# Message-passing GNN layer with pre-layernorm and residual: on-chip bucketing of edges by source node, node projections, pipelined edge MLP with segment sum, and node MLP, written with explicit semaphores on five engines

A Trainium2 kernel in raw Bass, reviewed for correctness before it was run.

## The reference

~~~python
import numpy as np
import jax
import jax.numpy as jnp
def _softmax(x, axis=-1):
    return jax.nn.softmax(x, axis=axis)
def _gelu(x):
    return jax.nn.gelu(x, approximate=True)
def _silu(x):
    return jax.nn.silu(x)
def _sigmoid(x):
    return jax.nn.sigmoid(x)
def _layernorm(x, axis=-1, eps=1e-05):
    m = jnp.mean(x, axis=axis, keepdims=True)
    v = jnp.var(x, axis=axis, keepdims=True)
    return (x - m) / jnp.sqrt(v + eps)
def _scatter_add(tgt, idx, src, axis=0):
    return tgt.at[idx].add(src)
def _segment_sum(src, seg, n):
    return jax.ops.segment_sum(src, seg, n)
kernel_name = 'mk_gnn_preln_d1_gnn_r8_98e71b'
def setup_inputs(seed: int=0):
    np.random.seed(seed)
    _w = jnp.asarray
    def _rec_inputs():
        import jax
        import jax.numpy as jnp
        _gk = jax.random.key(seed)
        x = -0.0005121 + 1.001 * jax.random.normal(jax.random.fold_in(_gk, 1), (12500, 64), jnp.float32)
        _s = jax.random.randint(jax.random.fold_in(_gk, 2), (100000,), 0, 12500, jnp.int32)
        _d = jax.random.randint(jax.random.fold_in(_gk, 3), (100000,), 0, 12500, jnp.int32)
        _loop = jnp.arange(12500, dtype=jnp.int32)
        src = jnp.concatenate([_s, _d, _loop])
        dst = jnp.concatenate([_d, _s, _loop])
        _o = jnp.argsort(dst, stable=True)
        src = src[_o]
        dst = dst[_o]
        edge_weight1 = jax.random.uniform(jax.random.fold_in(_gk, 12), (212500, 1), jnp.float32, 0.0, 0.999999)
        return (x, src, dst, edge_weight1)
    x, src, dst, edge_weight1 = _rec_inputs()
    def _L0_gnn_setup():
        import jax, jax.numpy as jnp
        import numpy as np
        N_NODES = 6250
        N_EDGES = 100000
        NODE_NF = 64
        HIDDEN_NF = 128
        def _linear_params(key, fan_in, fan_out):
            kw, kb = jax.random.split(key)
            bound = 1.0 / np.sqrt(fan_in)
            W = jax.random.uniform(kw, (fan_in, fan_out), minval=-bound, maxval=bound, dtype=jnp.float32)
            b = jax.random.uniform(kb, (fan_out,), minval=-bound, maxval=bound, dtype=jnp.float32)
            return (W, b)
        key = jax.random.key(seed)
        ks = jax.random.split(key, 8)
        h = jax.random.normal(ks[0], (N_NODES, NODE_NF), dtype=jnp.float32)
        row = jax.random.randint(ks[1], (N_EDGES,), 0, N_NODES)
        col = jax.random.randint(ks[2], (N_EDGES,), 0, N_NODES)
        dist = jax.random.uniform(ks[3], (N_EDGES, 1), dtype=jnp.float32)
        eW1, eb1 = _linear_params(ks[4], 2 * NODE_NF + 1, HIDDEN_NF)
        eW2, eb2 = _linear_params(ks[5], HIDDEN_NF, HIDDEN_NF)
        nW1, nb1 = _linear_params(ks[6], HIDDEN_NF + NODE_NF, HIDDEN_NF)
        nW2, nb2 = _linear_params(ks[7], HIDDEN_NF, NODE_NF)
        return {'h': h, 'row': row, 'col': col, 'dist': dist, 'eW1': eW1, 'eb1': eb1, 'eW2': eW2, 'eb2': eb2, 'nW1': nW1, 'nb1': nb1, 'nW2': nW2, 'nb2': nb2}
    _L0_gnn_all = _L0_gnn_setup()
    _L0_gnn_in = {k: v for k, v in _L0_gnn_all.items() if k in ('eW1', 'eb1', 'eW2', 'eb2', 'nW1', 'nb1', 'nW2', 'nb2')}
    del _L0_gnn_all
    return {'x': x, 'src': src, 'dst': dst, 'edge_weight1': edge_weight1, 'L0_gnn_eW1': _L0_gnn_in['eW1'], 'L0_gnn_eb1': _L0_gnn_in['eb1'], 'L0_gnn_eW2': _L0_gnn_in['eW2'], 'L0_gnn_eb2': _L0_gnn_in['eb2'], 'L0_gnn_nW1': _L0_gnn_in['nW1'], 'L0_gnn_nb1': _L0_gnn_in['nb1'], 'L0_gnn_nW2': _L0_gnn_in['nW2'], 'L0_gnn_nb2': _L0_gnn_in['nb2']}
def reference(x, src, dst, edge_weight1, L0_gnn_eW1, L0_gnn_eb1, L0_gnn_eW2, L0_gnn_eb2, L0_gnn_nW1, L0_gnn_nb1, L0_gnn_nW2, L0_gnn_nb2):
    import jax
    import jax.numpy as jnp
    def _L0_gnn_ref(h, row, col, dist, eW1, eb1, eW2, eb2, nW1, nb1, nW2, nb2):
        import jax, jax.numpy as jnp
        import numpy as np
        N_NODES = 6250
        N_EDGES = 100000
        NODE_NF = 64
        HIDDEN_NF = 128
        def _linear_params(key, fan_in, fan_out):
            kw, kb = jax.random.split(key)
            bound = 1.0 / np.sqrt(fan_in)
            W = jax.random.uniform(kw, (fan_in, fan_out), minval=-bound, maxval=bound, dtype=jnp.float32)
            b = jax.random.uniform(kb, (fan_out,), minval=-bound, maxval=bound, dtype=jnp.float32)
            return (W, b)
        edge_in = jnp.concatenate([h[row], h[col], dist], axis=1)
        e = jax.nn.silu(edge_in @ eW1 + eb1)
        e = jax.nn.silu(e @ eW2 + eb2)
        agg = jax.ops.segment_sum(e, row, num_segments=h.shape[0])
        node_in = jnp.concatenate([h, agg], axis=1)
        out = jax.nn.silu(node_in @ nW1 + nb1) @ nW2 + nb2
        return out
    h = jnp.maximum(_layernorm(x, axis=-1), 0.0)
    x = x + _L0_gnn_ref(h, src, dst, edge_weight1, L0_gnn_eW1, L0_gnn_eb1, L0_gnn_eW2, L0_gnn_eb2, L0_gnn_nW1, L0_gnn_nb1, L0_gnn_nW2, L0_gnn_nb2)
    return x
_drawn_inputs = setup_inputs
def setup_inputs(seed=0):
    import zlib
    import numpy as np
    out = dict(_drawn_inputs(seed))
    spreads = {}
    factors = {'edge_weight1': 43.543, 'L0_gnn_eb1': 2.706, 'L0_gnn_nb1': 4.602}
    for name, (base, spread) in spreads.items():
        noise = np.random.default_rng([zlib.crc32(name.encode()), seed]).standard_normal(out[name].shape)
        drawn = base * np.exp(spread * noise) if base else spread * noise
        out[name] = jnp.asarray(drawn.astype(out[name].dtype))
    for name, factor in factors.items():
        out[name] = (out[name] * factor).astype(out[name].dtype)
    return out
~~~

## The kernel

A first version; none has passed the check yet.

The kernel bins the 212,500 edges by 128-node source block with one-hot matmuls. It computes each edge's slot by prefix sums and scatters 16-byte edge records to DRAM, so that every 128-edge tile touches one node block only. Layernorm, ReLU and the two halves of the first edge layer are computed once per node: the source half stays in SBUF as three bf16 terms and the destination half goes to DRAM for gathering. A four-deep software pipeline then runs gather, edge MLP and one-hot segment sum over 440 groups of four tiles, and a final pass applies the node MLP and the residual.

~~~python
import concourse.bass as bass
from concourse import mybir
from contextlib import ExitStack
N, NF, HF = 12500, 64, 128
E = 212500
P = 128
NB = (N + P - 1) // P
NPAD = NB * P
LAST = N - (NB - 1) * P
NBIN = NB + 1
C = 1664
LASTC = E - (P - 1) * C
GC = 4
U = 4
NG = 440
NT = NG * U
ROWS = (NG + 1) * U * P
EPS = 1e-5
def ge(eng, sem, val):
    if not isinstance(val, int) or val > 0:
        eng.wait_ge(sem, val)
def gnn(nc, x, src, dst, ew, eW1, eb1, eW2, eb2, nW1, nb1, nW2, nb2, out):
    fp32, bf16, i32 = mybir.dt.float32, mybir.dt.bfloat16, mybir.dt.int32
    ALU, ACT, AX = mybir.AluOpType, mybir.ActivationFunctionType, mybir.AxisListType
    ds = bass.ds
    rec_d = nc.dram_tensor("rec_d", (ROWS, 4), i32).ap()
    q_d = nc.dram_tensor("q_d", (NPAD, HF), fp32).ap()
    hT_d = nc.dram_tensor("hT_d", (NF, NPAD), fp32).ap()
    with ExitStack() as ctx:
        def sb(name, shape, dt):
            return ctx.enter_context(nc.sbuf_tensor(name, shape, dt))
        def sem(name):
            return ctx.enter_context(nc.semaphore(name))
        iof = sb("iof", [P, P], fp32)
        iob = sb("iob", [P, P], bf16)
        pidx = sb("pidx", [P, 1], fp32)
        identf = sb("identf", [P, P], fp32)
        identb = sb("identb", [P, P], bf16)
        ones = sb("ones", [P, P], bf16)
        onef = sb("onef", [1, 1], fp32)
        Lm = sb("Lm", [P, P], bf16)
        zb = sb("zb", [P, GC * NBIN], bf16)
        W1ab = sb("W1ab", [NF, 2, HF], fp32)
        c_bc = sb("c_bc", [P, HF], fp32)
        b2_bc = sb("b2_bc", [P, HF], fp32)
        b2s = sb("b2s", [P, 3, HF], bf16)
        b2r = sb("b2r", [P, HF], fp32)
        msk = sb("msk", [P, 3], fp32)
        B2 = sb("B2", [P, U, HF], bf16)
        W2 = sb("W2", [HF, HF], fp32)
        eb1c = sb("eb1c", [HF, 1], fp32)
        nb1c = sb("nb1c", [HF, 1], fp32)
        nW1a = sb("nW1a", [NF, HF], fp32)
        nW1b = sb("nW1b", [HF, HF], fp32)
        nW2s = sb("nW2s", [HF, NF], fp32)
        nb2_bc = sb("nb2_bc", [P, NF], fp32)
        P3 = sb("P3", [P, NB * 3 * HF], bf16)
        BIG = sb("BIG", [P, NPAD], fp32)
        AGG = BIG
        def part(a, n):
            return BIG[:, a:a + n]
        REC = part(0, 4 * C).bitcast(i32).rearrange("p (c w) -> p c w", w=4)
        SRC = part(4 * C, C).bitcast(i32)
        DST = part(5 * C, C).bitcast(i32)
        IDX = part(6 * C, C).bitcast(i32)
        TWv = P3[:, 0:2 * C].bitcast(fp32)
        BT = sb("BT", [1, NT], i32)
        BK = sb("BK", [P, C], bf16)
        OH = [sb(f"OH{j}", [P, GC, NBIN], bf16) for j in range(2)]
        TT = [sb(f"TT{j}", [P, GC, NBIN], fp32) for j in range(2)]
        BASE = [sb(f"BASE{j}", [P, NBIN], fp32) for j in range(2)]
        cnt = [sb(f"cnt{j}", [P, NB], fp32) for j in range(2)]
        cnti = sb("cnti", [P, NB], i32)
        ccol = sb("ccol", [P, 1], fp32)
        posf = [sb(f"posf{j}", [P, GC], fp32) for j in range(2)]
        posi = sb("posi", [P, 2 * GC], i32)
        qa = sb("qa", [P, 2 * GC], i32)
        qb = sb("qb", [P, 2 * GC], i32)
        CB = 7
        NCH = NB // CB
        XC = [sb(f"XC{j}", [P, CB, NF], fp32) for j in range(2)]
        XM = sb("XM", [P, CB, NF], fp32)
        SQ = sb("SQ", [P, CB, NF], fp32)
        H = [sb(f"H{j}", [P, CB, NF], fp32) for j in range(2)]
        st = sb("st", [P, 4, CB], fp32)
        HT = [sb(f"HT{j}", [NF, CB * P], fp32) for j in range(2)]
        QS = [sb(f"QS{j}", [P, CB, HF], fp32) for j in range(2)]
        RS = [sb(f"RS{j}", [P, HF], fp32) for j in range(2)]
        RB = [sb(f"RB{k}", [P, U, 4], i32) for k in range(4)]
        G = [sb(f"G{k}", [P, HF], fp32) for k in range(4 * U)]
        OHb = [sb(f"OHb{k}", [P, U, P], bf16) for k in range(4)]
        OHf = [sb(f"OHf{k}", [P, U, P], fp32) for k in range(4)]
        OHT = [sb(f"OHT{k}", [P, U * P], bf16) for k in range(2)]
        E1 = [sb(f"E1{k}", [HF, U * P], fp32) for k in range(2)]
        E2 = [sb(f"E2{k}", [P, U * HF], fp32) for k in range(2)]
        INI = OHf[0][:, :, :].rearrange("p a b -> p (a b)").bitcast(i32)[:, 0:504]
        IOT = OHf[1]
        MT = OHb[1]
        FX = [XC[j][:, 0:4, :] for j in range(2)]
        FO = [H[j][:, 0:4, :] for j in range(2)]
        banks = [ctx.enter_context(nc.psum_tensor(f"bk{i}", [P, 512], fp32)) for i in range(8)]
        TPb = [banks[k][:, :].bitcast(bf16)[:, 0:512] for k in range(2)]
        names = ("cst io w ms ed edc o1 f1 hist hs cc ccc m mb bt o2 p2 d2 c2 pos a "
                 "xm sq h t1 ht pq p1 r1 p2c p3 qc fin htd qd ini scat0 scat1 scat2 scat3 "
                 "oh st ad tp z1 z2 ap oT of e1 e2 zero var rt hd fz fu fo fd outs one").split()
        s = {n: sem("s_" + n) for n in names}
        s_x = [sem(f"s_x{j}") for j in range(2)]
        s_hq = [sem(f"s_hq{j}") for j in range(2)]
        s_rec = [sem(f"s_rec{k}") for k in range(4)]
        s_g = [sem(f"s_g{k}") for k in range(4 * U)]
        s_fx = [sem(f"s_fx{k}") for k in range(2)]
        s_fh = [sem(f"s_fh{k}") for k in range(2)]
        s_os = [sem(f"s_os{k}") for k in range(2)]
        s_v = sem("s_v")
        NW = 12
        block = ctx.enter_context(nc.Block())
        NI = C // (2 * GC)
        nchunk = [min(4, NB - 4 * q) for q in range((NB + 3) // 4)]
        full = (P - 1) * C
        def stage_out(e, q):
            e.wait_ge(s["ht"], 2 * (q + 1))
            e.dma_start(hT_d[:, q * CB * P:(q + 1) * CB * P], HT[q % 2][:, :]).then_inc(s_hq[q % 2], 16)
            e.wait_ge(s["qc"], CB * (q + 1))
            e.dma_start(q_d[q * CB * P:(q + 1) * CB * P, :].rearrange("(b p) f -> p b f", p=P),
                        QS[q % 2][:, :, :]).then_inc(s_hq[q % 2], 16)
        def store(e, q):
            nb = nchunk[q]
            e.wait_ge(s["fo"], q + 1)
            rows = out[q * 512:min(N, q * 512 + nb * P), :]
            k = rows.shape[0] // P
            e.dma_start(rows[0:k * P, :].rearrange("(b p) f -> p b f", p=P), FO[q % 2][:, 0:k, :])\
             .then_inc(s_os[q % 2], 16)
            if k < nb:
                e.dma_start(rows[k * P:, :], FO[q % 2][0:LAST, k, :]).then_inc(s_os[q % 2], 16)
        @block.sync
        def _(e):
            e.wait_ge(s["ms"], 3)
            for t, a in ((SRC, src), (DST, dst)):
                e.dma_start(t[0:P - 1, :], a[0:full].rearrange("(p c) -> p c", c=C)).then_inc(s["ed"], 16)
                e.dma_start(t[P - 1:P, 0:LASTC], a[full:E].rearrange("(p c) -> p c", c=LASTC)).then_inc(s["ed"], 16)
            e.wait_ge(s["ini"], 1)
            for k in range(14):
                e.dma_start(rec_d.rearrange("(a p r) w -> a p (r w)", a=14, p=P)[k], INI).then_inc(s["zero"], 16)
            for t, a in ((W1ab[:, 0, :], eW1[0:NF, :]), (W1ab[:, 1, :], eW1[NF:2 * NF, :]),
                         (c_bc[:, :], eW1[2 * NF:2 * NF + 1, :].broadcast_to([P, HF])),
                         (b2_bc[:, :], eb2.rearrange("(a n) -> a n", a=1).broadcast_to([P, HF])),
                         (W2[:, :], eW2), (eb1c[:, :], eb1.rearrange("(n a) -> n a", a=1)),
                         (nb1c[:, :], nb1.rearrange("(n a) -> n a", a=1)),
                         (nW1a[:, :], nW1[0:NF, :]), (nW1b[:, :], nW1[NF:NF + HF, :]), (nW2s[:, :], nW2),
                         (nb2_bc[:, :], nb2.rearrange("(a n) -> a n", a=1).broadcast_to([P, NF]))):
                e.dma_start(t, a).then_inc(s["w"], 16)
            def load_x(t, c0, nb, sm):
                rows = x[c0 * P:min(N, (c0 + nb) * P), :]
                k = rows.shape[0] // P
                e.dma_start(t[:, 0:k, :], rows[0:k * P, :].rearrange("(b p) f -> p b f", p=P)).then_inc(sm, 16)
                if k < nb:
                    e.dma_start(t[0:LAST, k, :], rows[k * P:, :]).then_inc(sm, 16)
            for q in range(NCH):
                ge(e, s["xm"], q - 1)
                if q == NCH - 1:
                    e.wait_ge(s["ms"], 4)
                load_x(XC[q % 2], q * CB, CB, s_x[q % 2])
                if q:
                    stage_out(e, q - 1)
            stage_out(e, NCH - 1)
            for k in range(4):
                e.wait_ge(s[f"scat{k}"], 16 * (C // 4))
            rg = rec_d.rearrange("(g p u) w -> p g (u w)", p=P, u=U)
            def load_rec(i, k):
                g = i * 4 + k
                ge(e, s["st"], g - 3)
                ge(e, s["oh"], g - 3)
                e.dma_start(RB[k][:, :, :].rearrange("p u w -> p (u w)"),
                            rg[:, ds(g, 1), :].rearrange("p a w -> p (a w)")).then_inc(s_rec[k], 16)
            for k in range(4):
                load_rec(0, k)
            with e.Fori(1, NG // 4) as i:
                for k in range(4):
                    load_rec(i, k)
            for q, nb in enumerate(nchunk):
                ge(e, s["fo"], q - 1)
                ge(e, s["fz"], q - 1)
                if q == 0:
                    e.wait_ge(s_hq[0], 32 * (NCH // 2))
                    e.wait_ge(s_hq[1], 32 * (NCH // 2))
                    e.wait_ge(s["xm"], NCH)
                    e.wait_ge(s["h"], NCH)
                e.dma_start(HT[q % 2][:, 0:nb * P], hT_d[:, q * 512:q * 512 + nb * P]).then_inc(s_fh[q % 2], 16)
                load_x(FX[q % 2], q * 4, nb, s_fx[q % 2])
                if q:
                    store(e, q - 1)
            store(e, len(nchunk) - 1)
            for j in range(2):
                n = sum(16 * (1 + (4 * q + nchunk[q] == NB)) for q in range(j, len(nchunk), 2))
                e.wait_ge(s_os[j], n)
        @block.gpsimd
        def _(e):
            e.memset(SRC, NB * P).then_inc(s["ms"], 1)
            e.memset(DST, 0).then_inc(s["ms"], 1)
            e.memset(TWv, 0.0).then_inc(s["ms"], 1)
            e.iota(iof[:, :], pattern=[[1, P]], base=0, channel_multiplier=0,
                   allow_small_or_imprecise_dtypes=True).then_inc(s["io"], 1)
            e.iota(pidx[:, :], pattern=[[0, 1]], base=0, channel_multiplier=1,
                   allow_small_or_imprecise_dtypes=True).then_inc(s["io"], 1)
            e.memset(ones[:, :], 1.0).then_inc(s["io"], 1)
            e.memset(zb[:, :], 0.0).then_inc(s["io"], 1)
            e.memset(onef[:, :], 1.0).then_inc(s["io"], 1)
            iv = INI.rearrange("p (r w) -> p r w", w=4)
            e.memset(INI, 0).then_inc(s["cst"], 1)
            e.wait_ge(s["cst"], 1)
            e.memset(iv.bitcast(fp32)[:, :, 0:1], -1.0).then_inc(s["ini"], 1)
            e.iota(IOT[:, :, :].rearrange("p a b -> p (a b)")[:, 0:440], pattern=[[1, 440]], base=0,
                   channel_multiplier=0, allow_small_or_imprecise_dtypes=True).then_inc(s["io"], 1)
            e.wait_ge(s["zero"], 16 * 14)
            for c in range(C):
                if c % (2 * GC) == 0:
                    e.wait_ge(s["pos"], c // (2 * GC) + 1)
                e.indirect_dma_start(rec_d, bass.IndirectOffsetOnAxis(ap=IDX[:, c:c + 1], axis=0),
                                     REC[:, c, :], None).then_inc(s[f"scat{c % 4}"], 16)
            e.wait_ge(s_hq[0], 32 * (NCH // 2))
            e.wait_ge(s_hq[1], 32 * (NCH // 2))
            def gather(i, k):
                g = i * 4 + k
                for u in range(U):
                    if u == 0:
                        ge(e, s["z1"], g - 3)
                        e.wait_ge(s_rec[k], i * 16 + 16)
                    e.wait_ge(s["ini"], 1)
                    e.indirect_dma_start(G[k * U + u][:, :], None, q_d,
                                         bass.IndirectOffsetOnAxis(ap=RB[k][:, u, 1:2], axis=0))\
                     .then_inc(s_g[k * U + u], 16)
            for k in range(4):
                gather(0, k)
            with e.Fori(1, NG // 4) as i:
                for k in range(4):
                    gather(i, k)
        @block.vector
        def _(e):
            own = [0]
            def link(ins):
                own[0] += 1
                ins.then_inc(s_v, 1)
                e.wait_ge(s_v, own[0])
            e.wait_ge(s["io"], 5)
            link(e.tensor_copy(iob[:, :], iof[:, :]))
            e.tensor_scalar(identf[:, :], iof[:, :], pidx[:, :], None, ALU.is_equal)
            e.tensor_scalar(identb[:, :], iof[:, :], pidx[:, :], None, ALU.is_equal)
            link(e.tensor_scalar(Lm[:, :], iof[:, :], pidx[:, :], None, ALU.is_gt))
            e.wait_ge(s["ed"], 64)
            e.wait_ge(s["edc"], 32)
            link(e.tensor_single_scalar(IDX, SRC, 7, op=ALU.arith_shift_right))
            link(e.tensor_copy(BK[:, :], IDX))
            link(e.tensor_single_scalar(IDX, SRC, 127, op=ALU.bitwise_and))
            e.tensor_copy(REC[:, :, 0:1].bitcast(fp32), IDX.rearrange("p (c w) -> p c w", w=1))
            e.tensor_copy(REC[:, :, 1:2], DST.rearrange("p (c w) -> p c w", w=1))
            link(e.tensor_copy(REC[:, :, 2:3].bitcast(fp32), TWv.rearrange("p (c w) -> p c w", w=1)))
            link(e.memset(REC[:, :, 3:4], 0))
            link(e.memset(SQ[:, :, :], 0.0))
            iota_b = iob[:, 0:NBIN].rearrange("p (a w) -> p a w", a=1).broadcast_to([P, GC, NBIN])
            def onehot(j, g):
                bk = BK[:, ds(g * GC, GC)].rearrange("p (c w) -> p c w", w=1).broadcast_to([P, GC, NBIN])
                return e.tensor_tensor(OH[j][:, :, :], iota_b, bk, ALU.is_equal)
            with e.Fori(0, NI) as i:
                for j in range(2):
                    e.wait_ge(s["f1"], i * 2 + (j + 1))
                    onehot(j, i * 2 + j).then_inc(s["o1"], 1)
            e.wait_ge(s["hist"], 1)
            link(e.tensor_reduce(cnt[0][:, :],
                                 banks[0][:, 0:GC * NBIN].rearrange("p (j w) -> p w j", j=GC)[:, 0:NB, :],
                                 axis=AX.X, op=ALU.add))
            link(e.tensor_scalar(cnti[:, :], cnt[0][:, :], float(P - 1), None, ALU.add))
            link(e.tensor_single_scalar(cnti[:, :], cnti[:, :], 7, op=ALU.arith_shift_right))
            link(e.tensor_copy(cnt[0][:, :], cnti[:, :]))
            a, b, d = 0, 1, 1
            while d < NB:
                e.tensor_copy(cnt[b][:, 0:d], cnt[a][:, 0:d])
                link(e.tensor_tensor(cnt[b][:, d:NB], cnt[a][:, d:NB], cnt[a][:, 0:NB - d], ALU.add))
                a, b, d = b, a, 2 * d
            e.memset(BASE[0][:, 0:1], 0.0)
            e.memset(BASE[0][:, NB:NBIN], float(NT * P))
            link(e.tensor_scalar(BASE[0][:, 1:NB], cnt[a][:, 0:NB - 1], float(P), None, ALU.mult))
            e.sem_inc(s["hs"], 1)
            v0 = own[0]
            NV = 15
            with e.Fori(0, NI) as i:
                n = [0]
                def lk(ins):
                    n[0] += 1
                    ins.then_inc(s_v, 1)
                def at(k):
                    e.wait_ge(s_v, i * NV + (v0 + k))
                for j in range(2):
                    e.wait_ge(s["p2"], i * 2 + (j + 1))
                    onehot(j, i * 2 + j).then_inc(s["o2"], 1)
                for j in range(2):
                    g = i * 2 + j
                    e.wait_ge(s["p2"], g + 3)
                    bs = BASE[j][:, :].rearrange("p (a w) -> p a w", a=1).broadcast_to([P, GC, NBIN])
                    ps = banks[1 + j][:, 0:GC * NBIN].rearrange("p (c w) -> p c w", c=GC)
                    lk(e.tensor_tensor(TT[j][:, :, :], ps, bs, ALU.add))
                    e.wait_ge(s["o2"], g + 1)
                    at(n[0])
                    lk(e.tensor_tensor(TT[j][:, :, :], TT[j][:, :, :], OH[j][:, :, :], ALU.mult))
                    lk(e.tensor_tensor(BASE[1 - j][:, :], banks[3 + j][:, 0:NBIN], BASE[j][:, :], ALU.add))
                    at(n[0])
                    e.sem_inc(s["d2"], 1)
                    lk(e.tensor_reduce(posf[j][:, :], TT[j][:, :, :], axis=AX.X, op=ALU.add))
                    at(n[0])
                    lk(e.tensor_copy(posi[:, j * GC:(j + 1) * GC], posf[j][:, :]))
                at(n[0])
                lk(e.tensor_single_scalar(qa[:, :], posi[:, :], 0x7FFFFE00, op=ALU.bitwise_and))
                lk(e.tensor_scalar(qb[:, :], posi[:, :], 127, 2, ALU.bitwise_and, ALU.logical_shift_left))
                at(n[0])
                lk(e.tensor_tensor(qa[:, :], qa[:, :], qb[:, :], ALU.bitwise_or))
                at(n[0])
                lk(e.tensor_scalar(qb[:, :], posi[:, :], 7, 3, ALU.arith_shift_right, ALU.bitwise_and))
                at(n[0])
                lk(e.tensor_tensor(IDX[:, ds(i * (2 * GC), 2 * GC)], qa[:, :], qb[:, :], ALU.bitwise_or))
                at(n[0])
                e.sem_inc(s["pos"], 1)
                assert n[0] == NV
            own[0] += NV * NI
            e.wait_ge(s["cc"], 1)
            link(e.tensor_copy(ccol[0:NB, :], banks[0][0:NB, 0:1]))
            e.wait_ge(s["io"], 6)
            for k in range(4):
                ge(e, s["mb"], k)
                link(e.tensor_scalar(ccol[0:NB, :], ccol[0:NB, :], -440.0 if k else 0.0, None, ALU.add))
                e.tensor_scalar(MT[0:NB, :, :].rearrange("p a b -> p (a b)")[:, 0:440],
                                IOT[0:NB, :, :].rearrange("p a b -> p (a b)")[:, 0:440],
                                ccol[0:NB, :], None, ALU.is_ge).then_inc(s["m"], 1)
                e.wait_ge(s["mb"], k + 1)
                link(e.tensor_scalar(BT[0:1, k * 440:(k + 1) * 440], banks[0][0:1, 0:440],
                                     float(NB - 1), float(HF), ALU.min, ALU.mult))
            e.wait_ge(s["w"], 16 * 11)
            cur = b2_bc
            for q in range(3):
                e.tensor_scalar(msk[:, q:q + 1], pidx[:, :], float(q), None, ALU.is_equal)
                link(e.tensor_copy(b2s[:, q, :], cur[:, :]))
                if q < 2:
                    link(e.tensor_tensor(b2r[:, :], cur[:, :], b2s[:, q, :], ALU.subtract))
                    cur = b2r
            for q in range(3):
                link(e.tensor_scalar(b2s[:, q, :], b2s[:, q, :], msk[:, q:q + 1], None, ALU.mult))
            link(e.tensor_tensor(b2s[:, 0, :], b2s[:, 0, :], b2s[:, 1, :], ALU.add))
            link(e.tensor_tensor(b2s[:, 0, :], b2s[:, 0, :], b2s[:, 2, :], ALU.add))
            link(e.tensor_copy(B2[:, :, :], b2s[:, 0:1, :].broadcast_to([P, U, HF])))
            def bc(t):
                return t.rearrange("p (b f) -> p b f", f=1).broadcast_to([P, CB, NF])
            for q in range(NCH):
                X = XC[q % 2]
                nx = sum(16 * (1 + (r == NCH - 1)) for r in range(q % 2, q + 1, 2))
                e.wait_ge(s_x[q % 2], nx)
                link(e.tensor_reduce(st[:, 0, :], X[:, :, :], axis=AX.X, op=ALU.add))
                link(e.tensor_scalar(st[:, 1, :], st[:, 0, :], 1.0 / NF, None, ALU.mult))
                link(e.tensor_tensor(XM[:, :, :], X[:, :, :], bc(st[:, 1, :]), ALU.subtract))
                e.sem_inc(s["xm"], 1)
                if q == NCH - 3:
                    e.memset(X[:, CB - 1, :], 0.0).then_inc(s["ms"], 1)
                link(e.tensor_tensor(SQ[:, :, :], XM[:, :, :], XM[:, :, :], ALU.mult))
                link(e.tensor_reduce(st[:, 2, :], SQ[:, :, :], axis=AX.X, op=ALU.add))
                e.tensor_scalar(st[:, 2, :], st[:, 2, :], 1.0 / NF, EPS, ALU.mult, ALU.add).then_inc(s["var"], 1)
                e.wait_ge(s["rt"], q + 1)
                link(e.reciprocal(st[:, 3, :], st[:, 3, :]))
                link(e.tensor_tensor(XM[:, :, :], XM[:, :, :], bc(st[:, 3, :]), ALU.mult))
                ge(e, s["t1"], q - 1)
                e.tensor_scalar(H[q % 2][:, :, :], XM[:, :, :], 0.0, None, ALU.max).then_inc(s["h"], 1)
                for b in range(CB):
                    B = q * CB + b
                    e.wait_ge(s["p1"], B + 1)
                    o = 3 * HF * B
                    pq = banks[4 + B % 2]
                    e.tensor_tensor(RS[B % 2][:, :], pq[:, 0:HF], P3[:, o:o + HF], ALU.subtract).then_inc(s["r1"], 1)
                    e.wait_ge(s["p2c"], B + 1)
                    e.tensor_tensor(P3[:, o + 2 * HF:o + 3 * HF], RS[B % 2][:, :],
                                    P3[:, o + HF:o + 2 * HF], ALU.subtract).then_inc(s["p3"], 1)
            for k in range(4):
                e.wait_ge(s[f"scat{k}"], 16 * (C // 4))
            e.memset(AGG[:, :], 0.0).then_inc(s["ad"], 1)
            def build(i, k):
                g = i * 4 + k
                e.wait_ge(s_rec[k], i * 16 + 16)
                ge(e, s["tp"], g - 3)
                ge(e, s["of"], g - 3)
                for u in range(U):
                    ins = e.tensor_scalar(OHb[k][:, u, :], iob[:, :], RB[k][:, u, 0:1].bitcast(fp32),
                                          None, ALU.is_equal)
                ins.then_inc(s["oh"], 1)
                for u in range(U):
                    e.wait_ge(s_g[k * U + u], i * 16 + 16)
                    ins = e.scalar_tensor_tensor(out=G[k * U + u][:, :], in0=c_bc[:, :],
                                                 scalar=RB[k][:, u, 2:3].bitcast(fp32),
                                                 in1=G[k * U + u][:, :], op0=ALU.mult, op1=ALU.add)
                ins.then_inc(s["st"], 1)
            def add(g, k):
                e.wait_ge(s["ap"], g + 1)
                for u in range(U):
                    v = e.value_load(BT[0:1, ds(g * U + u, 1)], min_val=0, max_val=(NB - 1) * P)
                    e.wait_ge(s["ad"], g * U + (u + 1))
                    e.tensor_tensor(AGG[:, ds(v, P)], banks[6 + k % 2][:, u * P:(u + 1) * P],
                                    AGG[:, ds(v, P)], ALU.add).then_inc(s["ad"], 1)
            for k in range(4):
                build(0, k)
                if k >= 2:
                    add(k - 2, k - 2)
            with e.Fori(1, NG // 4) as i:
                for k in range(4):
                    build(i, k)
                    add(i * 4 + (k - 2), k % 4)
            for g in (NG - 2, NG - 1):
                add(g, g % 4)
            for q, nb in enumerate(nchunk):
                nx = sum(16 * (1 + (4 * r + nchunk[r] == NB)) for r in range(q % 2, q + 1, 2))
                e.wait_ge(s_fx[q % 2], nx)
                if q >= 2:
                    e.wait_ge(s_os[q % 2], 16 * (q // 2))
                nbb = nb2_bc[:, :].rearrange("p (a f) -> p a f", a=1).broadcast_to([P, nb, NF])
                link(e.tensor_tensor(XM[:, 0:nb, :], FX[q % 2][:, 0:nb, :], nbb, ALU.add))
                e.wait_ge(s["fu"], q + 1)
                e.tensor_tensor(FO[q % 2][:, 0:nb, :],
                                banks[2 + q % 2][:, 0:nb * NF].rearrange("p (b f) -> p b f", f=NF),
                                XM[:, 0:nb, :], ALU.add).then_inc(s["fo"], 1)
                link(e.memset(st[:, 0, 0:1], 0.0))
        @block.tensor
        def _(e):
            e.wait_ge(s["io"], 5)
            hp = banks[0][:, 0:GC * NBIN]
            e.matmul(hp, ones[:, :], zb[:, :], start=True, stop=False).then_inc(s["f1"], 2)
            with e.Fori(0, NI) as i:
                for j in range(2):
                    e.wait_ge(s["o1"], i * 2 + (j + 1))
                    e.matmul(hp, ones[:, :], OH[j][:, :, :].rearrange("p a b -> p (a b)"),
                             start=False, stop=False).then_inc(s["f1"], 1)
            e.matmul(hp, ones[:, :], zb[:, :], start=False, stop=True).then_inc(s["hist"], 1)
            e.sem_inc(s["p2"], 2)
            e.sem_inc(s["d2"], 2)
            W = NBIN
            with e.Fori(0, NI) as i:
                for j in range(2):
                    oh = OH[j][:, :, :].rearrange("p a b -> p (a b)")
                    e.wait_ge(s["o2"], i * 2 + (j + 1))
                    e.wait_ge(s["d2"], i * 2 + (j + 1))
                    ps, tot = banks[1 + j], banks[3 + j]
                    for c in range(GC):
                        e.matmul(tot[:, 0:W], ones[:, :], oh[:, c * W:(c + 1) * W], start=(c == 0), stop=(c == GC - 1))
                    e.matmul(ps[:, 0:GC * W], Lm[:, :], oh, start=True, stop=False)
                    for c in range(1, GC):
                        last = e.matmul(ps[:, c * W:GC * W], ones[:, :], oh[:, 0:(GC - c) * W],
                                        start=False, stop=(c == GC - 1))
                    last.then_inc(s["p2"], 1)
            e.wait_ge(s["hs"], 1)
            e.matmul(banks[0][0:NB, 0:1], cnt[1][0:1, :], onef[:, :], start=True, stop=True).then_inc(s["cc"], 1)
            for k in range(4):
                e.wait_ge(s["m"], k + 1)
                e.matmul(banks[0][0:1, 0:440], ones[0:NB, 0:1],
                         MT[0:NB, :, :].rearrange("p a b -> p (a b)")[:, 0:440],
                         start=True, stop=True).then_inc(s["mb"], 1)
            e.wait_ge(s["w"], 16 * 11)
            for q in range(NCH):
                e.wait_ge(s["h"], q + 1)
                for hb in range(2):
                    ge(e, s["ht"], 2 * q - 1 + hb)
                    bs = range(4 * hb, min(CB, 4 * hb + 4))
                    for b in bs:
                        last = e.matmul(banks[6 + hb][0:NF, (b - 4 * hb) * P:(b - 4 * hb + 1) * P],
                                        H[q % 2][:, b, :], identf[:, :], start=True, stop=True)
                    last.then_inc(s["t1"] if hb else s["hd"], 1)
                e.wait_ge(s["ht"], 2 * (q + 1))
                for b in range(CB):
                    B = q * CB + b
                    ge(e, s["r1"], B - 1)
                    ge(e, s["qc"], B - 1)
                    e.matmul(banks[4 + B % 2][:, 0:2 * HF], HT[q % 2][:, b * P:(b + 1) * P],
                             W1ab[:, :, :].rearrange("p a b -> p (a b)"), start=True, stop=True).then_inc(s["pq"], 1)
            def mA(g, k):
                e.wait_ge(s["oh"], g + 1)
                ge(e, s["oT"], g - 1)
                tp = TPb[k % 2]
                for u in range(U):
                    last = e.transpose(tp[:, u * P:(u + 1) * P], OHb[k][:, u, :], identb[:, :])
                last.then_inc(s["tp"], 1)
            def mB(g, k):
                e.wait_ge(s["oT"], g + 1)
                e.wait_ge(s["st"], g + 1)
                ge(e, s["e1"], g - 1)
                for u in range(U):
                    z = banks[2 + k % 2][:, u * P:(u + 1) * P]
                    v = e.value_load(BT[0:1, ds(g * U + u, 1)], min_val=0, max_val=(NB - 1) * P)
                    e.matmul(z, G[k * U + u][:, :], identf[:, :], start=True, stop=False)
                    for q in range(3):
                        last = e.matmul(z, P3[:, ds(v * 3 + q * HF, HF)], OHT[k % 2][:, u * P:(u + 1) * P],
                                        start=False, stop=(q == 2))
                last.then_inc(s["z1"], 1)
            def mC(g, k):
                e.wait_ge(s["e1"], g + 1)
                ge(e, s["e2"], g - 1)
                z = banks[4 + k % 2]
                e.matmul(z[:, :], ones[:, :], B2[:, :, :].rearrange("p a b -> p (a b)"), start=True, stop=False)
                for u in range(U):
                    last = e.matmul(z[:, u * HF:(u + 1) * HF], E1[k % 2][:, u * P:(u + 1) * P], W2[:, :],
                                    start=False, stop=(u == U - 1))
                last.then_inc(s["z2"], 1)
            def mD(g, k):
                e.wait_ge(s["e2"], g + 1)
                e.wait_ge(s["of"], g + 1)
                ge(e, s["ad"], (g - 1) * U + 1)
                for u in range(U):
                    last = e.matmul(banks[6 + k % 2][:, u * P:(u + 1) * P], E2[k % 2][:, u * HF:(u + 1) * HF],
                                    OHf[k][:, u, :], start=True, stop=True)
                last.then_inc(s["ap"], 1)
            e.wait_ge(s["p3"], NB)
            e.wait_ge(s["qc"], NB)
            for k in range(4):
                mA(k, k)
                if k >= 2:
                    mD(k - 2, k - 2)
                if k >= 1:
                    mC(k - 1, k - 1)
                mB(k, k)
            with e.Fori(1, NG // 4) as i:
                for k in range(4):
                    g = i * 4 + k
                    mA(g, k)
                    mD(i * 4 + (k - 2), (k - 2) % 4)
                    mC(i * 4 + (k - 1), (k - 1) % 4)
                    mB(g, k)
            mD(NG - 2, (NG - 2) % 4)
            mC(NG - 1, (NG - 1) % 4)
            mD(NG - 1, (NG - 1) % 4)
            e.wait_ge(s["ad"], NT + 1)
            for q in range(len(nchunk) + 1):
                if q < len(nchunk):
                    nb = nchunk[q]
                    e.wait_ge(s_fh[q % 2], 16 * (q // 2 + 1))
                    ge(e, s["fd"], q - 1)
                    z = banks[q % 2][:, 0:nb * P]
                    e.matmul(z, nW1b[:, :], AGG[:, q * 512:q * 512 + nb * P], start=True, stop=False)
                    e.matmul(z, nW1a[:, :], HT[q % 2][:, 0:nb * P], start=False, stop=True).then_inc(s["fz"], 1)
                if q:
                    r = q - 1
                    e.wait_ge(s["fd"], r + 1)
                    ge(e, s["fo"], r - 1)
                    for b in range(nchunk[r]):
                        last = e.matmul(banks[2 + r % 2][:, b * NF:(b + 1) * NF], E1[r % 2][:, b * P:(b + 1) * P],
                                        nW2s[:, :], start=True, stop=True)
                    last.then_inc(s["fu"], 1)
        @block.scalar
        def _(e):
            e.wait_ge(s["ms"], 3)
            ewf = ew.rearrange("n a -> (n a)")
            e.dma_start(TWv[0:P - 1, :], ewf[0:full].rearrange("(p c) -> p c", c=C)).then_inc(s["edc"], 16)
            e.dma_start(TWv[P - 1:P, 0:LASTC], ewf[full:E].rearrange("(p c) -> p c", c=LASTC)).then_inc(s["edc"], 16)
            for q in range(NCH):
                e.wait_ge(s["var"], q + 1)
                e.activation(st[:, 3, :], st[:, 2, :], ACT.Sqrt).then_inc(s["rt"], 1)
                if q >= 2:
                    e.wait_ge(s_hq[q % 2], 32 * (q // 2))
                for hb in range(2):
                    e.wait_ge(s["t1"] if hb else s["hd"], q + 1)
                    n = (4 - hb) * P
                    e.activation(HT[q % 2][:, hb * 512:hb * 512 + n], banks[6 + hb][0:NF, 0:n],
                                 ACT.Copy).then_inc(s["ht"], 1)
                for b in range(CB):
                    B = q * CB + b
                    o = 3 * HF * B
                    e.wait_ge(s["pq"], B + 1)
                    pq = banks[4 + B % 2]
                    e.activation(P3[:, o:o + HF], pq[:, 0:HF], ACT.Copy).then_inc(s["p1"], 1)
                    e.activation(QS[q % 2][:, b, :], pq[:, HF:2 * HF], ACT.Copy).then_inc(s["qc"], 1)
                    e.wait_ge(s["r1"], B + 1)
                    e.activation(P3[:, o + HF:o + 2 * HF], RS[B % 2][:, :], ACT.Copy).then_inc(s["p2c"], 1)
            def tcopy(g, k):
                e.wait_ge(s["tp"], g + 1)
                ge(e, s["z1"], g - 1)
                e.activation(OHT[k % 2][:, :], TPb[k % 2], ACT.Copy).then_inc(s["oT"], 1)
                ge(e, s["ap"], g - 3)
                e.activation(OHf[k][:, :, :], OHb[k][:, :, :], ACT.Copy).then_inc(s["of"], 1)
            def silu1(g, k):
                e.wait_ge(s["z1"], g + 1)
                ge(e, s["z2"], g - 1)
                e.activation(E1[k % 2][:, :], banks[2 + k % 2][:, :], ACT.Silu, bias=eb1c[:, :]).then_inc(s["e1"], 1)
            def silu2(g, k):
                e.wait_ge(s["z2"], g + 1)
                ge(e, s["ap"], g - 1)
                e.activation(E2[k % 2][:, :], banks[4 + k % 2][:, :], ACT.Silu).then_inc(s["e2"], 1)
            e.wait_ge(s["w"], 16 * 11)
            for k in range(4):
                tcopy(k, k)
                if k:
                    silu2(k - 1, k - 1)
                silu1(k, k)
            with e.Fori(1, NG // 4) as i:
                for k in range(4):
                    g = i * 4 + k
                    tcopy(g, k)
                    silu2(i * 4 + (k - 1), (k - 1) % 4)
                    silu1(g, k)
            silu2(NG - 1, (NG - 1) % 4)
            for q, nb in enumerate(nchunk):
                e.wait_ge(s["fz"], q + 1)
                ge(e, s["fu"], q - 1)
                e.activation(E1[q % 2][:, 0:nb * P], banks[q % 2][:, 0:nb * P], ACT.Silu, bias=nb1c[:, :])\
                 .then_inc(s["fd"], 1)
_INS = ["x", "src", "dst", "edge_weight1", "L0_gnn_eW1", "L0_gnn_eb1", "L0_gnn_eW2", "L0_gnn_eb2",
        "L0_gnn_nW1", "L0_gnn_nb1", "L0_gnn_nW2", "L0_gnn_nb2"]
def kernel(**inputs):
    import numpy as _np
    import concourse.bacc as _bacc
    from concourse import mybir as _mybir
    from concourse.bass_utils import run_bass_kernel_spmd as _run
    nc = _bacc.Bacc("TRN2", target_bir_lowering=False, num_devices=1)
    arrays, args = {}, []
    for name in _INS:
        a = _np.ascontiguousarray(inputs[name])
        arrays[f"in_{name}"] = a
        args.append(nc.dram_tensor(f"in_{name}", a.shape, _mybir.dt.from_np(a.dtype), kind="ExternalInput").ap())
    out = nc.dram_tensor("out_0", (N, NF), _mybir.dt.float32, kind="ExternalOutput").ap()
    gnn(nc, *args, out)
    return _run(nc, [arrays], core_ids=[0]).results[0]["out_0"]
~~~

## The check

The check is the build for the chip, then a run in the instruction-level simulator with its race detector on. The run must end, and the outputs must be finite and agree with the reference within bounds. The ways it can end:

A. it passes
B. a data race: two accesses to the same memory (SBUF, PSUM or DRAM) that nothing orders, a PSUM bank conflict among them
C. a semaphore race: a wait that different increments can meet, or an increment or clear that is not ordered with a wait and can change what the wait sees
D. deadlock or hang: instructions wait on each other for ever, whether the build finds the cycle, the simulator stops, or the run times out
E. NaN or inf turns up in an output or on the way
F. wrong values: finite, but they differ from the reference by more than the check allows
G. a read of memory that was never written or still holds another tile's data, or an access out of bounds
H. the build refuses the kernel: no space, an operand or instruction that the hardware rules do not allow, or a check of the builder such as low-precision accumulation
I. the chip stops the program with an error

## The review, before the run

**Space.** The SBUF tensors sum to about 209 KB per partition, of which `P3` is 75,264 B and `BIG` 50,176 B. That is under roughly 208 KiB (212,992 B) usable. PSUM is exactly eight banks. About 92 semaphores are used.

**Indices.**
- Tiles number at most 1660 + 98 = 1758, under `NT` = 1760.
- The 492 padding edges land at 225,280 and up, inside the spare 512 rows of group 440, which is never loaded.
- `BT` is clamped to block 97, so the largest `P3` column is 97·384 + 384 = 37,632, the exact width.
- The slot permutation `qa|qb` matches the `(g p u)` view.
- After seven scan steps the result is in `cnt[1]`, which the tensor engine reads.

**Histogram and position loops.** `f1`, `p2` and `d2` are primed with 2; through `f1` and `p2`, one-hot g waits for matmul g−2. The position loop makes 15 `lk` calls, which matches `NV`. The `d2` increments come from two engines, but the vector engine's first follows `p2 >= 3`, hence follows the tensor engine's own. `pos` rises only after the `IDX` write is waited for.

**DMA counts.** `w` 11·16, `ed` 64, `edc` 32, `zero` 14·16 and `scat` 416·16 are all waited at their full totals. `s_x`, `s_hq`, `s_fx`, `s_fh` and `s_os` alternate by parity, and each new DMA follows the consumer's earlier wait. The second DMA of the last chunk is counted.

**Main pipeline.**
- `OHb` is reused after `tp` and `of` reach g−3; `G` after `z1` g−3; `RB` after `st` and `oh` g−3; `OHf` after `ap` g−3.
- `OHT`, `E1` and `E2` are guarded at distance two. Banks 0–7 in this phase are guarded by `oT`, `e1`, `e2` and `ad`.
- `ad` ends at 1 + 1760, which is the final wait. The order mA(g), mD(g−2), mC(g−1), mB(g) against tcopy, silu2, silu1 gives no cycle.

**Aliases.** `AGG` over `REC`/`IDX` is cleared after all scatters. `TWv` in `P3`, `INI` and `IOT` in `OHf`, `MT` in `OHb`, and `FX`/`FO` in `XC`/`H` are each ordered through a semaphore chain.

**Uninitialised reads.** The ragged last block of `XC[1]` is cleared at q = 11 and loaded after `ms >= 4`. Empty record rows hold −1.0, 0, 0, 0, so their one-hot is zero and their gather index is valid.

**Numerics.** Three bf16 terms recover the fp32 projection, and counts are exact in fp32. The mapping of `eW1` and `nW1` rows agrees with the reference.

**Scatters in flight.** Up to 1664 indirect writes to `rec_d` run with no order among them. Their rows are distinct, so this is harmless unless the detector treats each scatter as writing the whole tensor.

**Least trusted place.** This is the projection evacuation on `banks[4 + B % 2]`.
- Scalar runs `activation(P3[:, o:o + HF], pq[:, 0:HF], ACT.Copy).then_inc(s["p1"], 1)` and goes straight on to `activation(QS[q % 2][:, b, :], pq[:, HF:2 * HF], ACT.Copy)`.
- Vector waits only for `p1 >= B + 1`, then reads `pq[:, 0:HF]` in `tensor_tensor(RS[B % 2]...)`.
- For every one of the 98 blocks, both engines may therefore read the same 2 KiB bank on all partitions. Nothing orders the `QS` read against the `RS` read.
- `qc` is waited by the tensor engine and by sync, never by vector before this read. Scalar waits for `r1` only after the `QS` copy.
- The columns are disjoint and both accesses are reads, so a byte-level check sees nothing.
- The Trainium skill's "PSUM — Partial Sum Buffer" states that two engines on one bank and quadrant collide even when both read, at any columns.
- A bank-level check covering reads would stop here at B = 0. A vector wait for `qc >= B + 1` before the subtract would close it.

Every other cross-engine bank reuse found is guarded. The verdict depends on whether the detector counts two reads as a bank conflict. The remaining doubt is builder rules, such as compute increments of 2 and register-offset stationary operands.

Chances: A 0.34, B 0.46, C 0.03, D 0.02, E 0.01, F 0.05, G 0.01, H 0.07, I 0.01.

Forecast: B

## The result

The version failed with a data race.

~~~text
PsumBankConflict: PSUM bank conflict (core 0): DVE READ(bk4) and the earlier Activation READ(bk4) both use PSUM bank 4, partitions 0-31, and nothing orders them: the earlier instruction is Activation instruction #7 and engine DVE is only synchronized with Activation instructions through #6. Two engines may not access one 2048-byte PSUM bank within the same 32-partition quadrant at the same time, reads included and whether or not their bytes overlap (here partitions 0-127 on Activation and 0-127 on DVE): the bank is one single-ported RAM per partition and the hardware does not arbitrate. On trn2 the NEFF runs to completion and NRT reports TRAINIUM_NC_ERROR_TYPE_PSUM_COLLISION (NRT_EXEC_COMPLETED_WITH_ERR, code 1004), a colliding read can return corrupted data and a colliding Activation or DVE write is mostly dropped; measured for every pairing of a PE write, an Activation read or write and a DVE read or write in one block, clean across quadrants and across banks. Order the two with a semaphore wait, or put them on different banks. (neuron-cc's scheduler fences such pairs, in a pass concourse does not run; Tile serializes the accesses to each PSUM bank.)
Prior Instruction I-9669 : ACT Activation out=[dt.float32@QS0_set:[[896, 128], [1, 128]]] in=[dt.float32@bk4_set+128:[[512, 128], [1, 128]], 0, 1, 0] func=ActivationFunctionType.Copy  update:S[s_qc]++1
Current Instruction I-6018 : DVE TensorTensor wait:S[s_p1]>=1 out=[dt.float32@RS0_set:[[128, 128], [1, 128]]] in=[dt.float32@bk4_set:[[512, 128], [1, 128]], dt.bfloat16@P3_set:[[37632, 128], [1, 128]]] op=AluOpType.subtract  update:S[s_r1]++1
~~~

## The repair

A later version passed the same check. Against the failing version:

~~~diff
--- before.py
+++ after.py
@@ -102,7 +102,7 @@
         TPb = [banks[k][:, :].bitcast(bf16)[:, 0:512] for k in range(2)]
         names = ("cst io w ms ed edc o1 f1 hist hs cc ccc m mb bt o2 p2 d2 c2 pos a "
                  "xm sq h t1 ht pq p1 r1 p2c p3 qc fin htd qd ini scat0 scat1 scat2 scat3 "
-                 "oh st ad tp z1 z2 ap oT of e1 e2 zero var rt hd fz fu fo fd outs one").split()
+                 "gt oh st ad tp z1 z2 ap oT of e1 e2 zero var rt hd fz fu fo fd outs one").split()
         s = {n: sem("s_" + n) for n in names}
         s_x = [sem(f"s_x{j}") for j in range(2)]
         s_hq = [sem(f"s_hq{j}") for j in range(2)]
@@ -225,7 +225,7 @@
                     if u == 0:
                         ge(e, s["z1"], g - 3)
                         e.wait_ge(s_rec[k], i * 16 + 16)
-                    e.wait_ge(s["ini"], 1)
+                        e.sem_inc(s["gt"], 1)
                     e.indirect_dma_start(G[k * U + u][:, :], None, q_d,
                                          bass.IndirectOffsetOnAxis(ap=RB[k][:, u, 1:2], axis=0))\
                      .then_inc(s_g[k * U + u], 16)
@@ -367,7 +367,7 @@
                 e.tensor_scalar(H[q % 2][:, :, :], XM[:, :, :], 0.0, None, ALU.max).then_inc(s["h"], 1)
                 for b in range(CB):
                     B = q * CB + b
-                    e.wait_ge(s["p1"], B + 1)
+                    e.wait_ge(s["qc"], B + 1)
                     o = 3 * HF * B
                     pq = banks[4 + B % 2]
                     e.tensor_tensor(RS[B % 2][:, :], pq[:, 0:HF], P3[:, o:o + HF], ALU.subtract).then_inc(s["r1"], 1)
~~~

## Which parts matter

Each of these was run through the same check:

- only the part of the repair at lines 105 to 105 (from `"oh st ad tp z1 z2 ap oT of e1 e2 zero var rt hd fz fu fo fd outs one"`) of the failing version: failed with a data race, as before
- only the part of the repair at lines 370 to 370 (from `e.wait_ge(s["p1"], B + 1)`) of the failing version: passed the check

## Why

**The fault.** Scalar evacuates each projection bank with two copies in a row:

`e.activation(P3[:, o:o + HF], pq[:, 0:HF], ACT.Copy).then_inc(s["p1"], 1)`
`e.activation(QS[q % 2][:, b, :], pq[:, HF:2 * HF], ACT.Copy).then_inc(s["qc"], 1)`

Vector reads the same bank for the remainder term and waits only for the first copy:

`e.wait_ge(s["p1"], B + 1)`
`e.tensor_tensor(RS[B % 2][:, :], pq[:, 0:HF], P3[:, o:o + HF], ALU.subtract)`

So `p1` frees vector at the moment scalar goes on to its second read of `pq`. Scalar's next wait, for `r1`, stands after the `QS` copy, so it does not hold that copy back.

**How the message comes about.** Counting scalar's work in code order, its two `dma_start` calls included, gives:
1. the two loads into `TWv`, #1 and #2;
2. the `Sqrt`, #3;
3. the two `HT` copies of q = 0, #4 and #5;
4. the `P3` copy for B = 0, #6;
5. the `QS` copy for B = 0, #7.

The tool says that DVE is synchronized with Activation "only" through #6 and that the earlier access is #7. That fits this count. The printed operands agree: DVE waits for `S[s_p1]>=1`, which is B + 1 at B = 0. The Activation instruction reads `bk4_set+128` into `QS0_set` and updates `s_qc`.

The columns are disjoint (0–127 and 128–255) and both accesses are reads. The tool objects all the same, because both use bank 4 in the same partition quadrants. The same code runs for all 98 blocks on banks 4 and 5; the tool stopped at the first.

**The repair.** The one line that matters changes vector's wait to `e.wait_ge(s["qc"], B + 1)`. Run alone, it passed the check.

- `qc` is raised by the `QS` copy itself, so vector reads the bank only after scalar's last read of it for that block.
- The dropped `p1` wait is still covered. The `P3` copy precedes the `QS` copy on the same in-order engine, so a wait that reaches #7 reaches #6 too.
- It closes no cycle. The `QS` copy needs no `r1` of its own block.
- The later side was already ordered. The matmul that refills the bank for B + 2 waits for `r1` and `qc` at B + 1, and scalar's next read of that bank waits for that matmul's `pq`.

This is a cure and not a silencing: it adds the missing order between the two accesses. Vector now waits for one more 128-column copy per block. `p1` is left with no waiter in the printed code.

**What has nothing to do with it.** Adding the name `gt`, run alone, failed as before. The change in `gather` replaces a repeated `e.wait_ge(s["ini"], 1)` by `e.sem_inc(s["gt"], 1)`, which no printed line waits on. That part alone is not run, but the passing run of the `qc` line without it shows that it is not needed.

**Not settled.** Whether the two reads overlap in time, and for how many blocks, is not shown. The check reports missing order, not measured overlap.

## On a chip

Yes, wherever the two reads overlap. The Trainium skill's "PSUM — Partial Sum Buffer" reports that a ScalarE read and a VectorE read of one bank and quadrant raise the collision error (status 1004) and mostly return wrong data, even at disjoint columns; here that would corrupt the bf16 remainder terms in `P3` or the gathered table `q_d`. Overlap is likely, since the `p1` increment that frees vector is also where scalar goes on to the `QS` copy, but no chip run of this kernel is shown.

## The review in hindsight

The review named the fault and the letter. The deciding step was to ask what scalar does after the increment that releases vector: it "goes straight on to" the `QS` copy of the same bank, and "Scalar waits for `r1` only after the `QS` copy". It then checked who waits on `qc` and found the tensor engine and sync, but not vector before this read.

It also judged by bank instead of by column, which is what made two disjoint reads count as a conflict. It placed the stop at B = 0, and the tool's `S[s_p1]>=1` confirms that. Its proposed fix, a vector wait for `qc >= B + 1`, is the line that passes alone.

The chance given to B, 0.46, reflected mainly one open point: whether the detector counts two reads as a conflict. The code could not settle that; the tool message does. The passing run of the single line also shows that this check does not object to the points the review left in doubt: the unordered scatters into `rec_d`, the increments of 2 and the register-offset stationary operands.

## What to carry to other kernels

When two engines evacuate one PSUM bank, check order by bank and quadrant, with reads against reads included, and not by columns. For each semaphore that lets a second engine into a bank, look at what the first engine does next: if it touches the same bank and quadrant again with nothing that makes it wait for the second engine first, and nothing makes the second engine wait for that later access either, the two are unordered. Here the cure was to wait on the increment attached to the first engine's last access before the hand-over; scalar runs in order, so that also covered its earlier copy.
